# A change to a kernel

A Trainium2 kernel in Tile for eight cores. Each change is traced through the code before it is run; then its result is given, and at the end why.

## The reference

~~~python
import numpy as np
import jax
import jax.numpy as jnp
def _softmax(x, axis=-1):
    return jax.nn.softmax(x, axis=axis)
def _gelu(x):
    return jax.nn.gelu(x, approximate=True)
def _silu(x):
    return jax.nn.silu(x)
def _sigmoid(x):
    return jax.nn.sigmoid(x)
def _layernorm(x, axis=-1, eps=1e-05):
    m = jnp.mean(x, axis=axis, keepdims=True)
    v = jnp.var(x, axis=axis, keepdims=True)
    return (x - m) / jnp.sqrt(v + eps)
def _scatter_add(tgt, idx, src, axis=0):
    return tgt.at[idx].add(src)
def _segment_sum(src, seg, n):
    return jax.ops.segment_sum(src, seg, n)
kernel_name = 'mk_vit_tower_d1_tok_img768_r4_7cfedf'
def setup_float32(seed: int=0):
    np.random.seed(seed)
    _w = jnp.asarray
    def _rec_inputs():
        import jax
        import jax.numpy as jnp
        _rk = jax.random.key(0)
        x = -0.000147625 + 0.999875 * jax.random.normal(jax.random.fold_in(_rk, 1), (64, 12, 224, 224), jnp.float32)
        return x
    x = _rec_inputs()
    def _L0_tok_setup():
        import jax, jax.numpy as jnp
        import numpy as np
        IMG = 224
        PATCH = 16
        EMBED = 192
        C = 12
        B = 64
        key = jax.random.key(0)
        k1, k2 = jax.random.split(key)
        x = jax.random.normal(k1, (B, C, IMG, IMG), dtype=jnp.float32)
        channel_weights = jax.random.normal(k2, (C, EMBED), dtype=jnp.float32)
        return {'x': x, 'channel_weights': channel_weights}
    _L0_tok_all = _L0_tok_setup()
    _L0_tok_in = {k: v for k, v in _L0_tok_all.items() if k in ('channel_weights',)}
    del _L0_tok_all
    def _L0_attn_setup():
        import jax, jax.numpy as jnp
        import numpy as np
        import math
        DIM = 192
        NUM_HEADS = 12
        HEAD_DIM = DIM // NUM_HEADS
        ORDER = 2
        SCALE = HEAD_DIM ** (-0.5)
        key = jax.random.key(0)
        ks = jax.random.split(key, 5)
        B, N, C = (8, 256, DIM)
        x = jax.random.normal(ks[0], (B, N, C), dtype=jnp.float32)
        w_qkv = jax.random.normal(ks[1], (C, 3 * C), dtype=jnp.float32) * C ** (-0.5)
        w_proj = jax.random.normal(ks[2], (C, C), dtype=jnp.float32) * C ** (-0.5)
        b_proj = jax.random.normal(ks[3], (C,), dtype=jnp.float32) * 0.02
        return {'x': x, 'w_qkv': w_qkv, 'w_proj': w_proj, 'b_proj': b_proj}
    _L0_attn_all = _L0_attn_setup()
    _L0_attn_in = {k: v for k, v in _L0_attn_all.items() if k in ('w_qkv', 'w_proj', 'b_proj')}
    del _L0_attn_all
    def _L0_ffn_setup():
        import jax, jax.numpy as jnp
        import numpy as np
        E, C, F, K = (8, 192, 768, 2)
        key = jax.random.key(0)
        k0, k1, k2, k3 = jax.random.split(key, 4)
        B, T = (8, 512)
        return {'x': jax.random.normal(k0, (B, T, C), jnp.float32), 'router_w': jax.random.normal(k1, (E, C), jnp.float32) * 0.02, 'w1': jax.random.normal(k2, (E, C, F), jnp.float32) * 0.02, 'b1': jnp.zeros((E, F), jnp.float32), 'w2': jax.random.normal(k3, (E, F, C), jnp.float32) * 0.02, 'b2': jnp.zeros((E, C), jnp.float32)}
    _L0_ffn_all = _L0_ffn_setup()
    _L0_ffn_in = {k: v for k, v in _L0_ffn_all.items() if k in ('router_w', 'w1', 'b1', 'w2', 'b2')}
    del _L0_ffn_all
    return {'x': x, 'L0_tok_channel_weights': _L0_tok_in['channel_weights'], 'L0_attn_w_qkv': _L0_attn_in['w_qkv'], 'L0_attn_w_proj': _L0_attn_in['w_proj'], 'L0_attn_b_proj': _L0_attn_in['b_proj'], 'L0_ffn_router_w': _L0_ffn_in['router_w'], 'L0_ffn_w1': _L0_ffn_in['w1'], 'L0_ffn_b1': _L0_ffn_in['b1'], 'L0_ffn_w2': _L0_ffn_in['w2'], 'L0_ffn_b2': _L0_ffn_in['b2']}
def reference_float32(x, L0_tok_channel_weights, L0_attn_w_qkv, L0_attn_w_proj, L0_attn_b_proj, L0_ffn_router_w, L0_ffn_w1, L0_ffn_b1, L0_ffn_w2, L0_ffn_b2):
    import jax
    import jax.numpy as jnp
    def _L0_tok_ref(x, channel_weights):
        import jax, jax.numpy as jnp
        import numpy as np
        IMG = 224
        PATCH = 16
        EMBED = 192
        C = 12
        B = 64
        Bb, Cc, H, W = x.shape
        K = PATCH
        n = H // K
        pooled = x.reshape(Bb, Cc, n, K, n, K).sum(axis=(3, 5))
        out = jnp.einsum('bcij,ce->bije', pooled, channel_weights)
        return out.reshape(Bb, n * n, EMBED)
    def _L0_attn_ref(x, w_qkv, w_proj, b_proj):
        import jax, jax.numpy as jnp
        import numpy as np
        import math
        DIM = 192
        NUM_HEADS = 12
        HEAD_DIM = DIM // NUM_HEADS
        ORDER = 2
        SCALE = HEAD_DIM ** (-0.5)
        B, N, C = x.shape
        H, Dh = (NUM_HEADS, HEAD_DIM)
        qkv = (x @ w_qkv).reshape(B, N, 3, H, Dh)
        qkv = jnp.transpose(qkv, (2, 0, 3, 1, 4))
        q, k, v = (qkv[0], qkv[1], qkv[2])
        q = q * SCALE
        qk = jnp.einsum('bhnd,bhmd->bhnm', q, k)
        attn = jnp.ones_like(qk)
        x_power = qk
        for i in range(1, ORDER + 1):
            attn = attn + x_power / math.factorial(i)
            if i < ORDER:
                x_power = x_power * qk
        attn = jax.nn.relu(attn)
        attn = attn / jnp.sum(attn, axis=-1, keepdims=True)
        out = jnp.einsum('bhnm,bhmd->bhnd', attn, v)
        out = jnp.transpose(out, (0, 2, 1, 3)).reshape(B, N, C)
        return out @ w_proj + b_proj
    def _L0_ffn_ref(x, router_w, w1, b1, w2, b2):
        import jax, jax.numpy as jnp
        import numpy as np
        E, C, F, K = (8, 192, 768, 2)
        B, T, Cc = x.shape
        flat = x.reshape(-1, Cc)
        logits = flat @ router_w.T
        probs = jax.nn.softmax(logits.astype(jnp.float32), axis=-1)
        top_w, top_i = jax.lax.top_k(probs, K)
        top_w = (top_w / top_w.sum(-1, keepdims=True)).astype(x.dtype)
        out = jnp.zeros_like(flat)
        for e in range(E):
            w_e = jnp.sum(top_w * (top_i == e), axis=-1)[:, None]
            h = jax.nn.gelu(flat @ w1[e] + b1[e], approximate=False)
            out = out + w_e * (h @ w2[e] + b2[e])
        return out.reshape(B, T, Cc)
    h = _L0_tok_ref(x, L0_tok_channel_weights)
    h = h + _L0_attn_ref(_layernorm(h, axis=-1), L0_attn_w_qkv, L0_attn_w_proj, L0_attn_b_proj)
    h = h + _L0_ffn_ref(_layernorm(h, axis=-1), L0_ffn_router_w, L0_ffn_w1, L0_ffn_b1, L0_ffn_w2, L0_ffn_b2)
    return h
_drawn_inputs = setup_float32
def setup_float32(seed=0):
    import zlib
    import numpy as np
    out = dict(_drawn_inputs(seed))
    spreads = {'L0_ffn_b1': (0.0, 0.8), 'L0_ffn_b2': (0.0, 2.0)}
    factors = {'L0_attn_w_qkv': 8.0,
     'L0_attn_w_proj': 8.0,
     'L0_attn_b_proj': 172.344,
     'L0_ffn_router_w': 8.0,
     'L0_ffn_w1': 8.0,
     'L0_ffn_w2': 8.0}
    for name, (base, spread) in spreads.items():
        noise = np.random.default_rng([zlib.crc32(name.encode()), seed]).standard_normal(out[name].shape)
        drawn = base * np.exp(spread * noise) if base else spread * noise
        out[name] = jnp.asarray(drawn.astype(out[name].dtype))
    for name, factor in factors.items():
        out[name] = (out[name] * factor).astype(out[name].dtype)
    return out
def setup_inputs():
    return {k: jnp.asarray(v).astype(jnp.bfloat16) for k, v in setup_float32(0).items()}
def reference(**inputs):
    out = reference_float32(**{k: v.astype(jnp.float32) for k, v in inputs.items()})
    return jax.tree.map(lambda v: v.astype(jnp.bfloat16), out)
~~~

## The kernel

This version passes the check below.

~~~python
from contextlib import ExitStack
import ml_dtypes
import numpy as np
import concourse.bass as bass
import concourse.tile as tile
from concourse import mybir
from concourse.libnrt import PhysicalAddress, get_dma_mask_from_physical, logical_to_physical_core_id
F32 = mybir.dt.float32
BF = mybir.dt.bfloat16
U32 = mybir.dt.uint32
I32 = mybir.dt.int32
ALU = mybir.AluOpType
ACTF = mybir.ActivationFunctionType
AX = mybir.AxisListType
EARLY = (4, 6)
LAG = 12
SKEW = 6
FIRST = 13
START = tuple(SKEW * i for i in range(8))
NB = 8
P = 98
NH, D, C = 12, 16, 192
E, FF = 8, 768
NS = 3
ND = 6
NX = 14
NT = E * NS + ND + NX
CAP = 13 * 128
ROW = 97
NTOK = 2 * P * NB
WS = 1536
def input_shard_spec():
    return {"x": (("core_a", "core_b", "hbm"), None, None, None)}
def _consts():
    bf = np.zeros((128, 128 + 98 + 128 + 128 + 14 + 14 + 6 + 384 + 85), np.float32)
    bf[:, 0:128] = np.eye(128)
    bf[:98, 128:226] = np.triu(np.ones((98, 98)), 1)
    bf[:, 226:354] = 1.0
    bf[0, 354:482] = 1.0
    p = np.arange(128)
    bf[:112, 482:496] = p[:112, None] // 8 == np.arange(14)[None]
    bf[:112, 496:503] = p[:112, None] // 16 == np.arange(7)[None]
    bf[16:, 503:510] = p[16:, None] // 16 == 1 + np.arange(7)[None]
    bf[:96, 510:516] = p[:96, None] // 16 == np.arange(6)[None]
    bf[12, 516 + 12:900:32] = 1.0
    bf[np.arange(13), 900 + 72 + np.arange(13)] = 1.0
    f = np.zeros((128, 108), np.float32)
    p = np.arange(128)[:, None]
    f[:, 43:51] = np.arange(8)
    f[:, 51:59] = np.arange(8) * CAP
    f[:, 59:72] = np.arange(13) * 128
    f[:, 72:92] = np.arange(20)
    f[:, 104] = np.arange(128)
    f[:, 105] = 1e-5
    f[:, 106] = np.e
    ids = np.zeros((128, NB * 4 + NT + E * NS), np.int32)
    for b in range(NB):
        for u in range(2):
            for k in range(2):
                ids[:98, b * 4 + u * 2 + k] = 2 * (b * 196 + 2 * np.arange(98) + u) + k
    spare = 2 * NTOK + np.arange(128)[:, None] + 128 * np.arange(NT + E * NS)[None]
    ids[:, NB * 4:] = spare
    return bf.astype(ml_dtypes.bfloat16), f, ids
def kernel(tc, ins, outs):
    nc = tc.nc
    out = outs[0]
    x = ins["x"]
    cw = ins["L0_tok_channel_weights"]
    wqkv, wproj, bproj = ins["L0_attn_w_qkv"], ins["L0_attn_w_proj"], ins["L0_attn_b_proj"]
    rw, w1, b1, w2, b2 = (ins["L0_ffn_" + n] for n in ("router_w", "w1", "b1", "w2", "b2"))
    Xd = nc.dram_tensor("xdisp", [E * CAP, ROW], U32, kind="Internal")
    Yd = nc.dram_tensor("ydisp", [2 * NTOK + 128 * (NT + E * NS), C], BF, kind="Internal")
    xsc, ysc, early = [], [], []
    cb, cf, ci = _consts()
    cb_d, cf_d, ci_d = nc.inline_tensor(cb, "cst_b"), nc.inline_tensor(cf, "cst_f"), nc.inline_tensor(ci, "cst_i")
    const = tc.sbuf_pool(name="const", bufs=1)
    with const as cp:
        cbt = cp.tile([128, cb.shape[1]], BF, name="cbt")
        cwb = cp.tile([13, C + 8], BF, name="cwb")
        nc.scalar.dma_start(out=cbt[:], in_=cb_d[:, :])
        nc.scalar.dma_start(out=cwb[0:12, 0:C], in_=cw[:, :])
        nc.scalar.dma_start(out=cwb[12:13, 0:C], in_=bproj[:].unsqueeze(0))
        rwt_s = cp.tile([8, C], BF, name="rwt_s")
        nc.scalar.dma_start(out=rwt_s[:], in_=rw[:, :])
        wq_s = cp.tile([96, 2, 576], BF, name="wq_s")
        nc.scalar.dma_start(out=wq_s[:], in_=wqkv[:, :].rearrange("(e p) n -> p e n", e=2))
        wp_s = cp.tile([96, 2, C + 8], BF, name="wp_s")
        nc.scalar.dma_start(out=wp_s[:, :, 0:C], in_=wproj[:, :].rearrange("(e p) n -> p e n", e=2))
        cft = cp.tile([128, cf.shape[1]], F32, name="cft")
        nc.scalar.dma_start(out=cft[:], in_=cf_d[:, :])
        Agt = cp.tile([13, 3, 128], BF, name="Agt")
        nc.scalar.dma_start(out=Agt[:], in_=cb_d[0:13, 516:900].rearrange("p (g m) -> p g m", g=3))
        cit = cp.tile([128, ci.shape[1]], I32, name="cit")
        nc.scalar.dma_start(out=cit[:], in_=ci_d[:, :])
        spare = []
        for j in range(ND + NX):
            spare.append(cp.tile([128, 1], I32, name=f"spare{j}")[:].bitcast(U32))
            nc.gpsimd.tensor_copy(spare[j].bitcast(I32), cit[:, NB * 4 + j:NB * 4 + j + 1])
        ident, ltri, ones, sel0 = cbt[:, 0:128], cbt[:, 128:226], cbt[:, 226:354], cbt[:, 354:482]
        ind1, indw, mask6 = cbt[0:112, 482:496], cbt[:, 496:510].rearrange("p (v j) -> p v j", v=2), cbt[0:96, 510:516]
        iota8, ecap, iota13, iota20, iotap = (
            cft[:, 43:51], cft[:, 51:59], cft[:, 59:72], cft[:, 72:92], cft[:, 104:105])
        epst, etile = cft[:P, 105:106], cft[:P, 106:107]
        W1 = cp.tile([97, E, WS], BF, name="W1")
        W2 = cp.tile([128, E, WS], BF, name="W2")
        b2b = cp.tile([128, E, C], BF, name="b2b")
        h2 = cp.tile([P, NB, 2, C], F32, name="h2")
        gates = cp.tile([P, NB, 2, 2], F32, name="gates")
        gdl = cp.tile([P, NB, 2], F32, name="gdl")
        NR = 3
        Vp = [cp.tile([P, 2, 4, 32], BF, name=f"Vp{i}") for i in range(NR)]
        phs = [cp.tile([128, 228], BF, name=f"ph{i}") for i in range(NR)]
        pTs = [cp.tile([12, 2, P], BF, name=f"pT{i}") for i in range(2)]
        ats = [cp.tile([P, 2, 160], BF, name=f"at{i}") for i in range(5)]
        PT = [[cp.tile([P, 4 * 392 + 32], BF, name=f"P{i}{g}") for g in range(3)] for i in range(NR)]
        xgT = [cp.tile([97, 2, 128], BF, name=f"xgT{i}") for i in range(3)]
        kbd = cp.tile([96, 2, 6, 32], BF, name="kbd")
        Ss = [cp.tile([P, 8], BF, name=f"S{i}") for i in range(NB + 1)]
        nc.vector.memset(Ss[0][:], 0.0)
        rows_of = cp.tile([128, 8], F32, name="rows_of")
        nc.gpsimd.memset(kbd[:], 0.0)
        for i in range(5):
            nc.gpsimd.memset(ats[i][:, :, 156:160], 1.0)
        for i in range(NR):
            nc.gpsimd.memset(Vp[i][:], 0.0)
            nc.gpsimd.memset(Vp[i][:, :, :, 12:13], 1.0)
            nc.gpsimd.memset(phs[i][:, 196:228], 0.0)
            for g in range(3):
                nc.gpsimd.memset(PT[i][g][:, 1568:1600], 0.0)
        for i in range(3):
            nc.gpsimd.memset(xgT[i][96:97, :, :], 1.0)
        for e in range(E):
            nc.gpsimd.memset(W2[:, e, 1152:1344], 0.0)
        W1f = W1[:].rearrange("p e f -> p (e f)")
        W2f = W2[:].rearrange("p e f -> p (e f)")
        clamp = "the table clamps the expert to 0..7 and the offset to the dispatched rows"
        RT = E * CAP - 128
        ntile, gate_steps = [0], {}
        def make_gates(ys):
            eb = cp.tile([P, 1], F32, name="eb")
            nc.gpsimd.tensor_scalar(out=eb[:], in0=ys[:P, 0:1], scalar1=float(np.float32(np.e)), scalar2=float(np.float32(np.e)), op0=ALU.min, op1=ALU.max)
            nc.gpsimd.tensor_tensor(out=gdl[:], in0=eb[:].unsqueeze(2).to_broadcast([P, NB, 2]), in1=gdl[:], op=ALU.pow)
        def finish_gates(ys):
            one = cp.tile([P, 1], F32, name="one")
            nc.vector.tensor_scalar(out=one[:], in0=ys[:P, 0:1], scalar1=1.0, scalar2=1.0, op0=ALU.min, op1=ALU.max)
            nc.vector.tensor_scalar(out=gates[:, :, :, 0], in0=gdl[:], scalar1=one[:, 0:1], scalar2=None, op0=ALU.add)
            nc.vector.reciprocal(gates[:, :, :, 0], gates[:, :, :, 0])
            nc.vector.tensor_tensor(out=gates[:, :, :, 1], in0=gdl[:], in1=gates[:, :, :, 0], op=ALU.mult)
        def table_regs(engine, lo, n, top):
            _, regs = nc.values_load_multi_w_load_instructions(
                ot[0:1, lo:lo + n], engines=[engine], min_val=0, max_val=top, skip_runtime_bounds_check_because=clamp)
            return regs
        def gather(row, mask=None):
            xg32 = eg.tile([128, ROW], U32, tag="xg", name="xg")
            ld = nc.sync.dma_start(out=xg32[:], in_=Xd[row, :])
            ix = xg32[:, 96:97]
            if mask is not None:
                ix = spare[ntile[0]]
                ntile[0] += 1
            return xg32, ix, mask, ld
        def expert_tile(j, gathered, wreg, e, ek, up_of, tp_of, yp_of, late):
            xg32, ix, mask, _ = gathered
            xg = xg32[:].bitcast(BF)
            tp = tp_of(j)
            for h in range(2):
                nc.tensor.transpose(out=tp[:, h, :], in_=xg[:, h * 96:(h + 1) * 96], identity=ident)
            xt = xgT[j % 3]
            nc.vector.tensor_copy(xt[0:96, :, :], tp[:])
            yield
            w1e = W1f[:, bass.ds(wreg, 2 * FF)] if e is None else W1[:, e, :]
            wa = w1e.rearrange("p (t a n r) -> p t a r n", t=2, a=3, r=2)
            hT = ek.tile([128, 6, 128], BF, tag="hT", name="hT", bufs=3)
            up = up_of(j)
            for m in range(6):
                nc.tensor.matmul(up[:, m, :], lhsT=wa[:, 0, m // 2, m % 2, :], rhs=xt[0:97, 0, :], start=True, stop=False)
                nc.tensor.matmul(up[:, m, :], lhsT=wa[0:96, 1, m // 2, m % 2, :], rhs=xt[0:96, 1, :], start=False, stop=True)
            if mask is not None:
                nc.vector.copy_predicated(out=ix, mask=mask, data=xg32[:, 96:97])
            nc.scalar.activation(out=hT[:], in_=up[:], func=ACTF.Gelu)
            yield
            yp = yp_of(j)
            w2e = W2f[:, bass.ds(wreg, 1344)] if e is None else W2[:, e, 0:1344]
            wd = w2e.rearrange("p (m c) -> p m c", c=C)
            ys = ek.tile([128, C], BF, tag="ys", name="ys")
            if e is None:
                nc.tensor.matmul(yp[:], lhsT=sel0, rhs=wd[:, 6, :], start=True, stop=False)
            for m in range(6):
                nc.tensor.matmul(yp[:], lhsT=hT[:, m, :], rhs=wd[:, m, :], start=m == 0 and e is not None, stop=m == 5)
            if e is None:
                nc.vector.tensor_copy(ys[:], yp[:])
            else:
                nc.vector.tensor_tensor(out=ys[:], in0=yp[:], in1=b2b[:, e, :], op=ALU.add)
            if j in gate_steps:
                gate_steps.pop(j)(ys)
            if late is None:
                send(ix, ys)
            else:
                late.append((ix, ys))
        def send(ix, ys):
            sct = nc.gpsimd.indirect_dma_start(
                out=Yd[:, :], out_offset=bass.IndirectOffsetOnAxis(ap=ix[:, 0:1], axis=0),
                in_=ys[:], in_offset=None)
            for o_ in ysc:
                tc.declare_no_dep(sct.ins, o_.ins, reason="rows of distinct pairs")
            ysc.append(sct)
        def run_experts(tiles, ek, up_of, tp_of, yp_of, ahead=8, late=None):
            flow, todo, gq, j = [], list(tiles), [], 0
            while todo or gq or flow:
                while todo and len(gq) < ahead:
                    g_, wreg, e = todo.pop(0)
                    gq.append((g_ if len(g_) == 4 else gather(*g_), wreg, e))
                if gq:
                    flow.append(expert_tile(j, *gq.pop(0), ek, up_of, tp_of, yp_of, late))
                    j += 1
                for g_ in flow[::-1]:
                    try:
                        next(g_)
                    except StopIteration:
                        flow.remove(g_)
                yield
        with tc.sbuf_pool(name="ek", bufs=16) as ek, \
                tc.sbuf_pool(name="eg", bufs=24) as eg, \
                tc.psum_pool(name="ppp", bufs=1) as ppp, \
                tc.psum_pool(name="mp", bufs=3) as mp, \
                ExitStack() as four:
          scp = four.enter_context(tc.psum_pool(name="scp", bufs=1))
          pooled = ppp.tile([128, 512], F32, name="pooled")
          scores = scp.tile([128, 4, 512], F32, name="scores")
          def up_of(j):
            return upp.tile([128, 6, 128], F32, tag="up", name="up")
          def early_tp(j):
            return pooled[0:96, 0:128].bitcast(BF).rearrange("p (h n) -> p h n", h=2)
          def early_yp(j):
            return mp.tile([128, C], F32, tag="m", name="yp")
          with tc.sbuf_pool(name="xp", bufs=6) as xp, \
                tc.sbuf_pool(name="wk", bufs=3) as wk, \
                tc.sbuf_pool(name="su", bufs=1) as su:
            Gw = cp.tile([12, 36], BF, name="Gw")
            zt = su.tile([128, E * NS * ROW], U32, name="zt")
            nc.gpsimd.memset(zt[:], 0)
            nc.gpsimd.tensor_copy(zt[:].rearrange("p (s w) -> p s w", w=ROW)[:, :, 96].bitcast(I32), cit[:, NB * 4 + NT:])
            wpj = cp.tile([85, 2, C + 8], BF, name="wpj")
            def fold_weights():
                def centred(src, n, name):
                    st = su.tile([n, 6], F32, name=name + "st")
                    mv = su.tile([n, 2], F32, name=name + "mv")
                    dst = su.tile([n, C], BF, name=name)
                    nc.vector.bn_stats(out=st[:], in_=src)
                    nc.vector.bn_aggr(out=mv[:], in_=st[:])
                    nc.vector.tensor_scalar(out=dst[:], in0=src, scalar1=mv[:, 0:1], scalar2=None, op0=ALU.subtract)
                    return dst
                cwc = centred(cwb[0:13, 0:C], 13, "cwc")
                rwc = centred(rwt_s[:], 8, "rwc")
                cps_ = mp.tile([96, 2, 3, 16], BF, tag="m", name="cTps")
                for e in range(2):
                    ch = slice(e * 96, e * 96 + 96)
                    nc.tensor.transpose(out=cps_[:, e, 0, 0:13], in_=cwb[0:13, ch], identity=ident[:13, :13])
                    nc.tensor.transpose(out=cps_[:, e, 1, 0:13], in_=cwc[:, ch], identity=ident[:13, :13])
                    nc.tensor.transpose(out=cps_[:, e, 2, 0:8], in_=rwc[:, ch], identity=ident[:8, :8])
                cT = su.tile([96, 2, 3, 16], BF, name="cT")
                nc.vector.tensor_copy(cT[:, :, 0:2, 0:13], cps_[:, :, 0:2, 0:13])
                nc.vector.tensor_copy(cT[:, :, 2, 0:8], cps_[:, :, 2, 0:8])
                gps = mp.tile([12, 12], F32, tag="m", name="gps")
                for e in range(2):
                    nc.tensor.matmul(gps[:], lhsT=cT[:, e, 1, 0:12], rhs=cT[:, e, 1, 0:12], start=e == 0, stop=e == 1)
                nc.vector.tensor_copy(Gw[:, 0:12], ident[0:12, 0:12])
                nc.vector.tensor_scalar(out=Gw[:, 12:24], in0=gps[:], scalar1=1.0 / C, scalar2=None, op0=ALU.mult)
                nc.vector.scalar_tensor_tensor(out=Gw[:, 24:36], in0=gps[:], scalar=1.0 / C, in1=Gw[:, 12:24],
                                               op0=ALU.mult, op1=ALU.subtract)
                yield
                qkv = mp.tile([96, 6, 12], F32, tag="m", name="qkvps")
                for i in range(6):
                    for e in range(2):
                        nc.tensor.matmul(qkv[:, i, :], lhsT=wq_s[:, e, 96 * i:96 * i + 96], rhs=cT[:, e, 1, 0:12],
                                         start=e == 0, stop=e == 1)
                qT = su.tile([96, 2, 12], BF, name="qT")
                nc.vector.tensor_scalar(out=qT[:], in0=qkv[:, 0:2, :], scalar1=0.25, scalar2=None, op0=ALU.mult)
                vbd = su.tile([96, 2, 85], BF, name="vbd")
                nc.vector.memset(vbd[:, :, 72:85], 0.0)
                mk = mask6.unsqueeze(2).to_broadcast([96, 6, 12])
                for e in range(2):
                    nc.vector.tensor_tensor(out=kbd[:, e, :, 0:12], in0=qkv[:, 2 + e, :].unsqueeze(1).to_broadcast([96, 6, 12]),
                                            in1=mk, op=ALU.mult)
                for e in range(2):
                    nc.vector.tensor_tensor(out=vbd[:, e, 0:72].rearrange("p (h c) -> p h c", h=6), in0=qkv[:, 4 + e, :].unsqueeze(1).to_broadcast([96, 6, 12]),
                                            in1=mk, op=ALU.mult)
                aps = mp.tile([12, 2, 6, 32], F32, tag="m", name="aps")
                for e in range(2):
                    nc.tensor.matmul(aps[:, e].rearrange("p h c -> p (h c)"), lhsT=qT[:, e, :],
                                     rhs=kbd[:, e].rearrange("p h c -> p (h c)"), start=True, stop=True)
                nc.vector.tensor_copy(Agt[0:12].rearrange("p g (s c) -> p (g s) c", c=32)[:, :, 0:12],
                                      aps[:].rearrange("p e h c -> p (e h) c")[:, :, 0:12])
                yield
                wtp = mp.tile([96, 2, 2, 96], BF, tag="m", name="wtp")
                for k in range(2):
                    for e in range(2):
                        nc.tensor.transpose(out=wtp[:, k, e, :], in_=wp_s[:, e, 96 * k:96 * k + 96], identity=ident[:96, :96])
                wpT = su.tile([96, 2, 2, 96], BF, name="wpT")
                nc.scalar.activation(out=wpT[:], in_=wtp[:], func=ACTF.Copy)
                rps = mp.tile([96, 3, 8], F32, tag="m", name="rps")
                for e in range(2):
                    for k in range(2):
                        nc.tensor.matmul(rps[:, e, :], lhsT=wpT[:, k, e, :], rhs=cT[:, k, 2, 0:8], start=k == 0, stop=k == 1)
                for k in range(2):
                    nc.tensor.matmul(rps[0:13, 2, :], lhsT=cT[:, k, 0, 0:13], rhs=cT[:, k, 2, 0:8], start=k == 0, stop=k == 1)
                nc.vector.tensor_copy(wp_s[:, :, C:C + 8], rps[:, 0:2, :])
                nc.vector.tensor_copy(cwb[:, C:C + 8], rps[0:13, 2, :])
                mps = mp.tile([85, 2, C + 8], F32, tag="m", name="mps")
                for e in range(2):
                    nc.tensor.matmul(mps[:, e, :], lhsT=vbd[:, e], rhs=wp_s[:, e, :], start=True, stop=e == 0)
                nc.tensor.matmul(mps[:, 1, :], lhsT=cbt[0:13, 900:985], rhs=cwb[:], start=False, stop=True)
                nc.vector.tensor_copy(wpj[:], mps[:])
            def transpose_tokens(src_of, dst):
                pt_ = mp.tile([85, 2, 196], BF, tag="m", name="tps")
                for u in range(2):
                    for e in range(2):
                        nc.tensor.transpose(out=pt_[:, e, u * P:(u + 1) * P], in_=src_of(u, e),
                                            identity=ident[:P, :P])
                nc.scalar.activation(out=dst, in_=pt_[:], func=ACTF.Copy)
            def load_image(b):
                xts = []
                for hf in range(2):
                    xt = xp.tile([112, 6, 2, 224], BF, tag="x", name="xt")
                    nc.sync.dma_start(out=xt[:], in_=x[b, 6 * hf:6 * hf + 6].rearrange("c (p r) w -> p c r w", r=2))
                    xts.append(xt)
                if b == 2:
                    nc.sync.dma_start(out=Xd[:, :].rearrange("(e c) w -> e (c w)", e=E)[:, 0:128 * NS * ROW]
                                      .rearrange("e (p w) -> p e w", p=128),
                                      in_=zt[:].rearrange("p (e w) -> p e w", e=E))
                load_experts(b)
                return xts
            def image(b):
                xts = load_image(b)
                qp = pooled[:, 0:336].rearrange("p (v i c) -> p v i c", v=2, i=14)
                for c in range(12):
                    for v in range(2):
                        for r in range(2):
                            nc.tensor.matmul(qp[:, v, :, c], lhsT=xts[c // 6][:, c % 6, r, 96 * v:96 * v + 128], rhs=ind1,
                                             start=r == 0, stop=r == 1)
                    if c == 5:
                        yield
                qs = wk.tile([128, 2, 14, 12], BF, tag="qs", name="qs")
                nc.vector.tensor_copy(qs[:], qp)
                yield
                yield
                yield
                pp = mp.tile([12, 14, 14], F32, tag="m", name="pp")
                for i in range(14):
                    for v in range(2):
                        nc.tensor.matmul(pp[:, i, 7 * v:7 * v + 7], lhsT=qs[:, v, i, :], rhs=indw[:, v, :], start=True, stop=True)
                pT = pTs[b % 2]
                nc.vector.tensor_copy(pT[0:12, :, :], pp[:].rearrange("p i j -> p (i j)").rearrange("p (n u) -> p u n", u=2))
                yield
                yield
                tk = mp.tile([P, 2, 36], F32, tag="m", name="tk")
                for u in range(2):
                    nc.tensor.matmul(tk[:, u, :], lhsT=pT[0:12, u, :], rhs=Gw[:], start=True, stop=True)
                ts_ = wk.tile([P, 2, 36], F32, tag="ts", name="ts")
                nc.vector.tensor_copy(ts_[:], tk[:])
                pr = wk.tile([P, 2, 2, 12], F32, tag="pr", name="pr")
                nc.vector.tensor_tensor(out=pr[:], in0=ts_[:, :, 12:36].rearrange("p u (v c) -> p u v c", v=2),
                                        in1=ts_[:, :, 0:12].unsqueeze(2).to_broadcast([P, 2, 2, 12]), op=ALU.mult)
                rs = wk.tile([P, 2], F32, tag="rs", name="rs")
                nc.vector.tensor_reduce(out=rs[:], in_=pr[:].rearrange("p u v c -> p u (v c)"), axis=AX.X, op=ALU.add)
                nc.scalar.activation(out=rs[:], in_=rs[:], func=ACTF.Sqrt, bias=epst, scale=1.0)
                nc.vector.reciprocal(rs[:], rs[:])
                vp = Vp[b % NR]
                for u in range(2):
                    nc.vector.tensor_scalar(out=vp[:, u, :, 0:12], in0=ts_[:, u, 0:12].unsqueeze(1).to_broadcast([P, 4, 12]),
                                            scalar1=rs[:, u:u + 1], scalar2=None, op0=ALU.mult)
                vs_ = wk.tile([P, 13], BF, tag="vs_", name="vs_", bufs=5)
                nc.gpsimd.tensor_tensor(out=vs_[:], in0=vp[:, 0, 0, 0:13], in1=vp[:, 1, 0, 0:13], op=ALU.add)
                at = ats[b % 5]
                nc.gpsimd.tensor_copy(at[:, :, 144:156], ts_[:, :, 0:12])
                yield
                yield
                yield
                yield
                vT = mp.tile([128, 2, P], BF, tag="m", name="vT")
                for u in range(2):
                    nc.tensor.transpose(out=vT[:, u, :], in_=vp[:, u].rearrange("p s c -> p (s c)"), identity=ident[:P, :P])
                ph = phs[b % NR]
                nc.vector.tensor_copy(ph[:, 0:196], vT[:].rearrange("p u n -> p (u n)"))
                yield
                bq = wk.tile([128, 3, 196], BF, tag="bq", name="bq")
                b0 = mp.tile([128, 2, 196], F32, tag="m", name="b0")
                b1_ = mp.tile([128, 196], F32, tag="m", name="b1_")
                for g in range(3):
                    nc.tensor.matmul(b0[:, g, :] if g < 2 else b1_[:], lhsT=Agt[:, g, :], rhs=ph[0:13, 0:196], start=True, stop=True)
                nc.vector.tensor_copy(bq[:, 0:2, :], b0[:])
                nc.scalar.activation(out=bq[:, 2, :], in_=b1_[:], func=ACTF.Copy)
                yield
                yield
                pts = PT[b % NR]
                for g in range(3):
                    for kt in range(2):
                        half = scores[:, :, kt * 256:kt * 256 + 196]
                        for s in range(4):
                            nc.tensor.matmul(half[:, s, :], lhsT=ph[32 * s:32 * s + 32, kt * P:kt * P + 128],
                                             rhs=bq[32 * s:32 * s + 32, g, :], start=True, stop=True)
                        nc.scalar.activation(out=pts[g][:, 784 * kt:784 * kt + 784].rearrange("p (s n) -> p s n", s=4),
                                             in_=half[:P], func=ACTF.Square)
                        yield
                yield
                av = mp.tile([128, 2, 156], F32, tag="m", name="av")
                vo = [vp[:, kt].rearrange("p s c -> p (s c)")[:, 0:13] for kt in range(2)]
                nc.tensor.matmul(av[:].rearrange("p u (h d) -> p (u h) d", d=13), lhsT=ones[:P, :],
                                 rhs=vs_[:].unsqueeze(1).to_broadcast([P, 2 * NH, 13]),
                                 start=True, stop=False, skip_group_check=True)
                for u in range(2):
                    for h in range(NH):
                        for kt in range(2):
                            nc.tensor.matmul(av[:, u, h * 13:(h + 1) * 13],
                                             lhsT=pts[h // 4][:, kt * 784 + (h % 4) * 196 + u * P:kt * 784 + (h % 4) * 196 + u * P + 128],
                                             rhs=vo[kt], start=False, stop=(h == NH - 1 and kt == 1),
                                             skip_group_check=True)
                    if u == 0:
                        yield
                avv = av[:P].rearrange("p u (h d) -> p (u h) d", d=13)
                rec = wk.tile([P, 24], F32, tag="rec", name="rec")
                nc.vector.reciprocal(rec[:], avv[:, :, 12])
                nc.vector.tensor_tensor(out=at[:, :, 0:144].rearrange("p u (h d) -> p u h d", h=NH),
                                        in0=avv[:, :, 0:12].rearrange("p (u h) d -> p u h d", u=2),
                                        in1=rec[:].rearrange("p (u h) -> p u h", u=2).unsqueeze(3).to_broadcast([P, 2, NH, 12]), op=ALU.mult)
                yield
                yield
                aT = wk.tile([85, 2, 196], BF, tag="aT", name="aT")
                transpose_tokens(lambda u, e: at[:, u, e * 72:e * 72 + 85], aT[:])
                yield
                yield
                yield
                pj = mp.tile([P, 2, C + 8], F32, tag="m", name="pj")
                for u in range(2):
                    for e, k in ((0, 72), (1, 85)):
                        nc.tensor.matmul(pj[:, u, :], lhsT=aT[0:k, e, u * P:(u + 1) * P], rhs=wpj[0:k, e, :], start=e == 0, stop=e == 1)
                lg = pj[:, :, C:C + 8]
                xw32 = wk.tile([P, 2, 2, ROW], U32, tag="xw", name="xw")
                xw = xw32[:].bitcast(BF)
                mx = wk.tile([P, 2, 8], F32, tag="mx", name="mx")
                ix = wk.tile([P, 2, 8], U32, tag="ix", name="ix")
                for u in range(2):
                    nc.vector.max(out=mx[:, u, :], in_=lg[:, u, :])
                    nc.vector.max_index(out=ix[:, u, :], in_max=mx[:, u, :], in_values=lg[:, u, :])
                ef = wk.tile([P, 2, 2], F32, tag="ef", name="ef")
                nc.vector.tensor_copy(ef[:], ix[:, :, 0:2])
                oh = wk.tile([P, 4, 8], F32, tag="oh", name="oh")
                nc.vector.tensor_tensor(out=oh[:], in0=iota8[:P, :].unsqueeze(1).to_broadcast([P, 4, 8]),
                                        in1=ef[:].rearrange("p u k -> p (u k)").unsqueeze(2).to_broadcast([P, 4, 8]),
                                        op=ALU.is_equal)
                oc = wk.tile([P, 2, 8], BF, tag="oc", name="oc")
                ohv = oh[:].rearrange("p (u k) e -> p u k e", k=2)
                nc.vector.tensor_tensor(out=oc[:], in0=ohv[:, :, 0, :], in1=ohv[:, :, 1, :], op=ALU.add)
                S = Ss[b]
                nc.vector.tensor_tensor(out=Ss[b + 1][:], in0=S[:], in1=oc[:, 0, :], op=ALU.add)
                nc.vector.tensor_tensor(out=Ss[b + 1][:], in0=Ss[b + 1][:], in1=oc[:, 1, :], op=ALU.add)
                st = wk.tile([P, 2, 6], F32, tag="st", name="st")
                mv = wk.tile([P, 2, 2], F32, tag="mv", name="mv")
                rs2 = wk.tile([P, 2], F32, tag="rs2", name="rs2")
                for u in range(2):
                    nc.vector.bn_stats(out=st[:, u, :], in_=pj[:, u, 0:C])
                    nc.vector.bn_aggr(out=mv[:, u, :], in_=st[:, u, :])
                if b < 6:
                    nc.scalar.activation(out=rs2[:], in_=mv[:, :, 1], func=ACTF.Sqrt, bias=epst, scale=1.0)
                    nc.vector.reciprocal(rs2[:], rs2[:])
                else:
                    nc.vector.tensor_scalar(out=rs2[:], in0=mv[:, :, 1], scalar1=1e-5, scalar2=None, op0=ALU.add)
                    var, t2 = wk.tile([P, 2], F32, tag="var", name="var"), wk.tile([P, 2], F32, tag="t2", name="t2")
                    nc.vector.tensor_copy(var[:], rs2[:])
                    nc.vector.tensor_scalar(out=t2[:].bitcast(I32), in0=var[:].bitcast(I32), scalar1=1, scalar2=None,
                                            op0=ALU.logical_shift_right)
                    nc.vector.tensor_scalar(out=rs2[:].bitcast(I32), in0=t2[:].bitcast(I32), scalar1=-1.0,
                                            scalar2=float(0x5f3759df), op0=ALU.mult, op1=ALU.add)
                    for _ in range(3):
                        nc.vector.tensor_tensor(out=t2[:], in0=rs2[:], in1=rs2[:], op=ALU.mult)
                        nc.vector.scalar_tensor_tensor(out=t2[:], in0=t2[:], scalar=-0.5, in1=var[:], op0=ALU.mult, op1=ALU.mult)
                        nc.vector.scalar_tensor_tensor(out=rs2[:], in0=t2[:], scalar=1.5, in1=rs2[:], op0=ALU.add, op1=ALU.mult)
                nc.scalar.activation(out=h2[:, b, :, :], in_=pj[:, :, 0:C], func=ACTF.Copy)
                for u in range(2):
                    nc.vector.tensor_scalar(out=xw[:, u, 0, 0:C], in0=pj[:, u, 0:C], scalar1=mv[:, u, 0:1],
                                            scalar2=rs2[:, u:u + 1], op0=ALU.subtract, op1=ALU.mult)
                nc.gpsimd.tensor_copy(xw32[:, :, :, 96].bitcast(I32),
                                      cit[:P, b * 4:b * 4 + 4].rearrange("p (u k) -> p u k", u=2))
                nc.gpsimd.tensor_copy(xw[:, :, 1, 0:C], xw[:, :, 0, 0:C])
                for _ in range(4 if b == NB - 1 else 5):
                    yield
                rk = mp.tile([P, 2, 8], F32, tag="m", name="rk")
                nc.tensor.matmul(rk[:, 0, :], lhsT=ltri[:P, :P], rhs=oc[:, 0, :], start=True, stop=False)
                nc.tensor.matmul(rk[:, 0, :], lhsT=ones[:P, :P], rhs=S[:], start=False, stop=True)
                nc.tensor.matmul(rk[:, 1, :], lhsT=ltri[:P, :P], rhs=oc[:, 1, :], start=True, stop=False)
                nc.tensor.matmul(rk[:, 1, :], lhsT=ones[:P, :P], rhs=oc[:, 0, :], start=False, stop=False)
                nc.tensor.matmul(rk[:, 1, :], lhsT=ones[:P, :P], rhs=S[:], start=False, stop=True)
                if b == NB - 1:
                    cps = mp.tile([128, 8], F32, tag="m", name="cps")
                    nc.tensor.matmul(cps[:], lhsT=ones[:P, :128], rhs=Ss[NB][:], start=True, stop=True)
                    nc.vector.tensor_copy(rows_of[:], cps[:])
                if b + 1 in EARLY:
                    top = 128.0 * (1 + EARLY.index(b + 1))
                    cb5 = mp.tile([P, 8], F32, tag="m", name="cb5")
                    nc.tensor.matmul(cb5[:], lhsT=ones[:P, :P], rhs=Ss[b + 1][:], start=True, stop=True)
                    gap = wk.tile([P, 8], F32, tag="gap", name="gap")
                    nc.vector.tensor_scalar(out=gap[:], in0=cb5[:], scalar1=-1.0, scalar2=top, op0=ALU.mult, op1=ALU.add)
                    nc.vector.scalar_tensor_tensor(out=gap[:], in0=gap[:], scalar=0.0, in1=ident[:P, 0:1].to_broadcast([P, 8]),
                                                   op0=ALU.max, op1=ALU.mult)
                    nc.vector.tensor_tensor(out=Ss[b + 1][:], in0=Ss[b + 1][:], in1=gap[:], op=ALU.add)
                rr = wk.tile([P, 2, 8], F32, tag="rr", name="rr")
                nc.vector.tensor_tensor(out=rr[:], in0=rk[:], in1=ecap[:P, :].unsqueeze(1).to_broadcast([P, 2, 8]), op=ALU.add)
                pm = wk.tile([P, 2, 2, 8], F32, tag="pm", name="pm")
                nc.vector.tensor_tensor(out=pm[:], in0=ohv, in1=rr[:].unsqueeze(2).to_broadcast([P, 2, 2, 8]), op=ALU.mult)
                posi = wk.tile([P, 4], U32, tag="posi", name="posi")
                pos = wk.tile([P, 4], F32, tag="pos", name="pos")
                nc.vector.tensor_reduce(out=pos[:], in_=pm[:].rearrange("p u k e -> p (u k) e"), axis=AX.X, op=ALU.add)
                nc.vector.tensor_copy(posi[:], pos[:])
                for k in range(2):
                    for u in range(2):
                        j = u * 2 + k
                        sct = nc.gpsimd.indirect_dma_start(
                            out=Xd[:, :], out_offset=bass.IndirectOffsetOnAxis(ap=posi[:, j:j + 1], axis=0),
                            in_=xw32[:, u, k, :], in_offset=None)
                        for o_ in xsc + early:
                            tc.declare_no_dep(sct.ins, o_.ins, reason="rows of distinct slots")
                        xsc.append(sct)
                nc.gpsimd.tensor_tensor(out=gdl[:, b, :], in0=mx[:, :, 1], in1=mx[:, :, 0], op=ALU.subtract)
                nc.gpsimd.tensor_tensor(out=gdl[:, b, :], in0=gdl[:, b, :], in1=rs2[:], op=ALU.mult)
            def load_experts(b):
                if b == 3:
                    nc.sync.dma_start(out=W1[0:96, :, 0:FF], in_=w1[:, 0:96, :].rearrange("e c f -> c e f"))
                elif b == 4:
                    nc.sync.dma_start(out=W1[96:97, :, 0:FF], in_=b1[:, :].unsqueeze(0))
                    nc.sync.dma_start(out=W1[0:96, :, FF:2 * FF], in_=w1[:, 96:192, :].rearrange("e c f -> c e f"))
                elif b >= 5:
                    m2 = b - 5
                    nc.sync.dma_start(
                        out=W2[:, :, m2 * 384:(m2 + 1) * 384],
                        in_=w2[:, m2 * 256:(m2 + 1) * 256, :].rearrange("e (p r) c -> p e (r c)", r=2))
                if b == 7:
                    nc.sync.dma_start(out=W2[0:1, :, 1152:1344], in_=b2[:, :].unsqueeze(0))
                    nc.sync.dma_start(out=b2b[:], in_=b2[:, :].unsqueeze(0).to_broadcast([128, E, C]))
            fold = fold_weights()
            flow = []
            nxt, tick = 0, 0
            upp, late = None, []
            ready, pend, active, count = [], [], [], [0]
            def tiles_step():
                if pend:
                    g_, e = pend.pop(0)
                    active.append(expert_tile(count[0], g_, None, e, ek, up_of, early_tp, early_yp, late))
                    count[0] += 1
                for g_ in active[::-1]:
                    try:
                        next(g_)
                    except StopIteration:
                        active.remove(g_)
            with tc.manual_schedule(engines={mybir.EngineType.PE, mybir.EngineType.Pool}):
                while nxt < NB or flow:
                    if nxt < NB and tick >= START[nxt]:
                        flow.append([0, image(nxt), nxt])
                        nxt += 1
                    if tick in (START[-1] + 24, START[-1] + 26):
                        for _ in range(min(3, len(late))):
                            send(*late.pop(0))
                    for f_ in sorted(flow, key=lambda f_: not FIRST <= f_[0] < FIRST + 6):
                        try:
                            next(f_[1])
                            f_[0] += 1
                        except StopIteration:
                            flow.remove(f_)
                            if f_[2] + 1 in EARLY:
                                t = EARLY.index(f_[2] + 1)
                                rows_ = [slice(e * CAP + 128 * t, e * CAP + 128 * t + 128) for e in range(E)]
                                got = [gather(r_) for r_ in rows_]
                                early.extend(g_[3] for g_ in got)
                                ready.append((tick + LAG, [(got[e], e) for e in range(E)]))
                    if ready and tick >= ready[0][0]:
                        pend.extend(ready.pop(0)[1])
                    if tick == START[-1] + FIRST + 6:
                        four.close()
                        upp = four.enter_context(tc.psum_pool(name="upp", bufs=2))
                    if upp is not None:
                        tiles_step()
                    if tick in (1, 6, 11):
                        next(fold, None)
                    tick += 1
                while ready:
                    pend.extend(ready.pop(0)[1])
                while pend or active:
                    while late:
                        send(*late.pop(0))
                    tiles_step()
                while late:
                    send(*late.pop(0))
            tb = cp.tile([128, 8 * 8 + 24 + 80 + 20 * 8 * 3 + 20 * 12], F32, name="tb")
            o = [0]
            def tt(*shape):
                n = int(np.prod(shape))
                ap = tb[:, o[0]:o[0] + n]
                o[0] += n
                return ap.rearrange("p (a b) -> p a b", b=shape[1]) if len(shape) == 2 else ap
            NJ = ND + NX
            cnt, dcnt, ntl, tend, zer, cmp_ = tt(8), tt(8), tt(8), tt(8), tt(8), tt(8)
            nc.vector.tensor_copy(cnt, rows_of[:])
            nc.vector.memset(zer, 0.0)
            gt = tt(8, 13 - NS)
            nc.vector.tensor_tensor(out=gt, in0=cnt.unsqueeze(2).to_broadcast([128, 8, 13 - NS]),
                                    in1=iota13[:, NS:13].unsqueeze(1).to_broadcast([128, 8, 13 - NS]), op=ALU.is_gt)
            nc.vector.tensor_reduce(out=ntl, in_=gt, axis=AX.X, op=ALU.add)
            nc.vector.tensor_tensor_scan(out=tend, data0=ntl, data1=zer, initial=0.0, op0=ALU.add, op1=ALU.add)
            nc.vector.tensor_tensor(out=dcnt[:, 0:7], in0=cnt[:, 1:8], in1=cnt[:, 0:7], op=ALU.subtract)
            nc.vector.tensor_scalar(out=dcnt[:, 7:8], in0=cnt[:, 7:8], scalar1=-1.0, scalar2=None, op0=ALU.mult)
            G, Gn, Gd = tt(NJ, 8), tt(NJ, 8), tt(NJ, 8)
            nc.vector.tensor_tensor(out=G, in0=iota20.unsqueeze(2).to_broadcast([128, NJ, 8]),
                                    in1=tend.unsqueeze(1).to_broadcast([128, NJ, 8]), op=ALU.is_ge)
            nc.vector.tensor_tensor(out=Gn, in0=G, in1=ntl.unsqueeze(1).to_broadcast([128, NJ, 8]), op=ALU.mult)
            nc.vector.tensor_tensor(out=Gd, in0=G, in1=dcnt.unsqueeze(1).to_broadcast([128, NJ, 8]), op=ALU.mult)
            ej, ts, nd = tt(NJ), tt(NJ), tt(NJ)
            nc.vector.tensor_reduce(out=ej, in_=G, axis=AX.X, op=ALU.add)
            nc.vector.tensor_reduce(out=ts, in_=Gn, axis=AX.X, op=ALU.add)
            nc.vector.tensor_reduce(out=nd, in_=Gd, axis=AX.X, op=ALU.add)
            kj, off = tt(NJ), tt(NJ)
            nc.vector.tensor_tensor(out=kj, in0=iota20, in1=ts, op=ALU.subtract)
            vm = cp.tile([128, NJ], U32, name="vm")
            cj, hi, lb, va, vb = tt(NJ), tt(NJ), tt(NJ), tt(NJ), tt(NJ)
            nc.vector.tensor_scalar(out=cj, in0=nd, scalar1=cnt[:, 0:1], scalar2=None, op0=ALU.add)
            nc.vector.tensor_scalar(out=ej, in0=ej, scalar1=7.0, scalar2=None, op0=ALU.min)
            nc.vector.tensor_scalar(out=kj, in0=kj, scalar1=float(12 - NS), scalar2=float(NS), op0=ALU.min, op1=ALU.add)
            nc.vector.tensor_scalar(out=kj, in0=kj, scalar1=128.0, scalar2=None, op0=ALU.mult)
            nc.vector.tensor_scalar(out=off, in0=cj, scalar1=-128.0, scalar2=0.0, op0=ALU.add, op1=ALU.max)
            nc.vector.tensor_tensor(out=off, in0=off, in1=kj, op=ALU.min)
            nc.vector.tensor_tensor(out=hi, in0=cj, in1=off, op=ALU.subtract)
            nc.vector.tensor_tensor(out=lb, in0=kj, in1=off, op=ALU.subtract)
            ot = cp.tile([128, 2 * NJ + 1], I32, name="ot")
            nc.vector.scalar_tensor_tensor(out=ot[:, 0:NJ], in0=ej, scalar=float(CAP), in1=off, op0=ALU.mult, op1=ALU.add)
            nc.vector.tensor_scalar(out=ot[:, NJ:2 * NJ], in0=ej, scalar1=float(WS), scalar2=None, op0=ALU.mult)
            nc.vector.tensor_copy(ot[:, 2 * NJ:2 * NJ + 1], tend[:, 7:8])
            nc.vector.tensor_tensor(out=va, in0=hi, in1=iotap.to_broadcast([128, NJ]), op=ALU.is_gt)
            nc.vector.tensor_tensor(out=vb, in0=lb, in1=iotap.to_broadcast([128, NJ]), op=ALU.is_le)
            nc.vector.tensor_tensor(out=vm[:], in0=va, in1=vb, op=ALU.mult)
          rows = table_regs(mybir.EngineType.SP, 0, ND, RT)
          wofs = table_regs(mybir.EngineType.PE, NJ, ND, (E - 1) * WS)
          bank = [mp.tile([128, 512], F32, tag="m", name="bank") for _ in range(3)]
          def tp_of(j):
            return (pooled if j % 2 else bank[2])[0:96, 0:128].bitcast(BF).rearrange("p (h n) -> p h n", h=2)
          def yp_of(j):
            return bank[j % 2][:, 0:C]
          tiles = [((slice(e * CAP + 128 * t, e * CAP + 128 * t + 128),), None, e) for e in range(E) for t in range(len(EARLY), NS)]
          dyn = [((bass.ds(rows[j], 128), vm[:, j:j + 1]), wofs[j], None) for j in range(ND)]
          order = tiles[:4]
          for j in range(ND):
            order += [dyn[j]] + tiles[4 + j:5 + j]
          gate_steps.update({2: make_gates, 7: finish_gates})
          with tc.manual_schedule(engines={mybir.EngineType.PE}):
            for _ in run_experts(order, ek, up_of, tp_of, yp_of):
                pass
        ovf = nc.values_load(ot[0:1, 2 * NJ:2 * NJ + 1], min_val=0, max_val=NJ,
                             skip_runtime_bounds_check_because="a sum of eight tile counts")
        with tc.If(ovf > ND):
            rows = table_regs(mybir.EngineType.SP, ND, NX, RT)
            wofs = table_regs(mybir.EngineType.PE, NJ + ND, NX, (E - 1) * WS)
            with tc.sbuf_pool(name="xk", bufs=4) as ek, \
                    tc.sbuf_pool(name="xg", bufs=10) as eg, \
                    tc.psum_pool(name="xu", bufs=2) as upp, \
                    tc.psum_pool(name="xt", bufs=2) as tpp, \
                    tc.psum_pool(name="xy", bufs=2) as ypp, \
                    tc.manual_schedule(engines={mybir.EngineType.PE}):
                more = [((bass.ds(rows[j], 128), vm[:, ND + j:ND + j + 1]), wofs[j], None) for j in range(NX)]
                for _ in run_experts(more, ek, lambda j: upp.tile([128, 6, 128], F32, tag="up", name="up"),
                                     lambda j: tpp.tile([96, 2, 128], BF, tag="t", name="tp"),
                                     lambda j: ypp.tile([128, C], F32, tag="y", name="yp"), ahead=6):
                    pass
        with tc.sbuf_pool(name="fin", bufs=1) as fp:
            NC_ = 8
            BC = NB // NC_
            every = fp.tile([P, NC_, 7, BC, 2 * C], BF, name="every")
            fins = [fp.tile([P, BC, 2, C], BF, name=f"fin{i}") for i in range(NC_)]
            Yv = Yd[0:2 * NTOK, :].rearrange("(b p u k) c -> p b u k c", b=NB, u=2, k=2)
            for b in range(NB):
                yt = fp.tile([P, 2, 2, C], BF, name=f"yt{b}")
                nc.sync.dma_start(out=yt[:], in_=Yv[:, b])
                for u in range(2):
                    tmp = fp.tile([P, C], F32, name=f"tmp{b}{u}")
                    nc.vector.scalar_tensor_tensor(out=tmp[:], in0=yt[:, u, 0, :], scalar=gates[:, b, u, 0:1],
                                                   in1=h2[:, b, u, :], op0=ALU.mult, op1=ALU.add)
                    nc.vector.scalar_tensor_tensor(out=fins[b // BC][:, b % BC, u, :], in0=yt[:, u, 1, :],
                                                   scalar=gates[:, b, u, 1:2], in1=tmp[:], op0=ALU.mult, op1=ALU.add)
            og = out[:, :, :].rearrange("(r b) (p u) e -> p r b (u e)", r=8, u=2)
            fvs = [f_[:].rearrange("p b u c -> p b (u c)") for f_ in fins]
            with tc.collective(replica_groups=[list(range(8))], shared_outs=[every[:]], sems=NC_) as cc:
                recvs = cc.sems
                for arm in tc.SwitchCoreId([mybir.EngineType.Pool, mybir.EngineType.SP]):
                    r = arm.logical % 8
                    base = arm.logical - r
                    p0 = PhysicalAddress.from_phys(logical_to_physical_core_id(base, arm.node_id_4), node_id=arm.node_id_4)
                    if r == 0:
                        cc.wait_entry_barrier(synchronizes=[every[:]])
                        tot = 0
                        for s in range(1, 8):
                            mk = get_dma_mask_from_physical(logical_to_physical_core_id(base + s, arm.node_id_4), p0.phys)
                            tot += bin(mk).count("1")
                        for c in range(NC_):
                            bs = slice(c * BC, (c + 1) * BC)
                            nc.sync.dma_start(out=og[:, 0, bs], in_=fvs[c])
                            cc.wait_inc(recvs[c], tot, acquire=[every[:, c]])
                            nc.sync.dma_start(out=og[:, 1:8, bs], in_=every[:, c])
                    else:
                        mk = get_dma_mask_from_physical(arm.pa.phys, p0.phys)
                        for c in range(NC_):
                            cc.remote_dma(every[:, c, r - 1], fvs[c], remote_sem=recvs[c], pid=p0.pnc, routing_id=p0.rid, dma_engine_mask=mk)
~~~

## The check

Each version is built for the chip and then run in the instruction-level simulator with its race detector on. The run must end, and the outputs must be finite and agree with the reference within bounds. A version can fail by a data race, a semaphore race, a deadlock, NaN or inf, wrong values, a read of memory that it has not written, or a refusal by the build. The simulator fills memory that was never written with NaN and refuses most reads of bytes that still belong to an earlier tile. Tile gives a tile its slot at its first write; tiles of one tag take their slots in the order in which the code first writes them, while other ready work may be reordered; a deadlock over slots is found when the kernel is built.

## Change 1, to the kernel above

~~~diff
--- before.py
+++ after.py
@@ -22,8 +22,8 @@
 NH, D, C = 12, 16, 192
 E, FF = 8, 768
 NS = 3
-ND = 6
-NX = 14
+ND = 2
+NX = 18
 NT = E * NS + ND + NX
 CAP = 13 * 128
 ROW = 97
~~~

### Trace

1. The diff has one hunk.
 - `ND = 6` becomes 2. It sets the dynamic tiles of the main run, the `rows`/`wofs` register loads, `dyn`, `order`, the test `ovf > ND` and the `vm` offset.
 - `NX = 14` becomes 18. It sets the register loads, the `more` list and the `vm` columns of the conditional run.
 - `NT`, `NJ` and the `spare` list depend on both.

2. Do any shapes move? `NT = 24 + ND + NX` is 24+20 = 44 before and 24+2+18 = 44 after. `NJ` stays 20, so `iota20`, `tb`, `ot` (41 columns), `vm` (20 columns) and `Yd` are unchanged. `spare` has 20 entries, and `ntile` reaches 2 in the main run and 20 after the conditional one. No index leaves its range.

3. Table slices: `table_regs(SP, 0, ND, RT)` reads columns 0..1, and the conditional call starts at `ND` = 2 and reads 2..19. For PE they are `NJ` = 20..21, then 22..39. `vm[:, ND + j:ND + j + 1]` covers 2..19. The two runs together cover all 20 dynamic tiles once. Register totals per engine remain 2+18 = 20, equal to 6+14. No new limit is visible in the printed lines.

4. PSUM of the conditional run: `xu` has two buffers of 6·128·4 = 3072 bytes, two banks each, so 4 banks. `xt` takes 2 and `xy` takes 2, so 8 banks in all. This does not depend on `NX`. `eg` has 10 slots against `ahead=6`, and each tile retires after its generator ends, so 18 trips rotate as 14 did.

5. Gate steps: `gate_steps.update({2: make_gates, 7: finish_gates})` needs main-run tiles numbered 2 and 7. Is the run long enough? With `order = tiles[:4]` (4 entries) and two trips of the loop at two entries each, the length is 8, so j runs 0..7. Step 7 is the last tile, and `gates` does get written.

6. Does `order` still hold every static tile? `tiles` has `e in range(8)`, `t in range(len(EARLY), NS)` = {2}, so 8 entries, one for rows 256..383 of each expert. `order = tiles[:4]` takes experts 0..3. The loop line is `order += [dyn[j]] + tiles[4 + j:5 + j]`.
 - j=0: dyn[0], tiles[4].
 - j=1: dyn[1], tiles[5]. The loop ends.
 With six trips, j=2 and j=3 added tiles[6] and tiles[7], and j=4,5 added empty slices. Now the tiles of experts 6 and 7 are never appended.

7. Could another run cover rows 256..383 of experts 6 and 7? Early tiles use `128 * t` with t = 0 and 1, rows 0..255. Dynamic tiles count `cnt > iota13[:, NS:13]`, that is beyond 384. Each valid lane must satisfy `lb <= iotap`, where `lb = kj - off` and `kj` is at least 3·128 = 384; lanes below that row are masked to a `spare` destination. So the dynamic path discards these rows even when its window overlaps them.

8. Are those rows occupied? After image 5 (`b + 1 = 6`, second entry of `EARLY`) the gap code uses `top = 256` and raises each expert's count to at least 256. Images 6 and 7 therefore place every pair at slots 256 or above. These are 2·196·2 = 784 pairs over eight experts, so some reach experts 6 and 7 and their first ones fall in rows 256..383 unless the earlier count already reached 384. About 294 pairs per expert come from six images, so the window is normally filled, partly or wholly.

9. Consequence: `send` is the only writer of `Yd`, through indices carried in column 96 of `Xd`. The pairs in those rows get no write. `Yd` is an `Internal` tensor without any clearing; the zero fill `zt` goes to `Xd` only. At the end `nc.sync.dma_start(out=yt[:], in_=Yv[:, b])` reads all 2·1568 rows, the missing ones included. Never-written memory holds NaN in this simulator. Then `scalar_tensor_tensor` multiplies `yt` by `gates` and adds `h2`, so NaN reaches `fins` and the output.

10. Ordering check: the final loads come after all sends on the `Yd` tensor, and `ysc` waives ordering only between scatters of distinct pairs. `ovf > 2` merely runs more tiles in the conditional block. Neither gives a race.

11. Weighing: the lost tiles 6 and 7 are certain at build time and independent of schedule. Nothing found earlier stops the build. The forecast is NaN from unwritten `Yd` rows, in the output; a report worded as an unwritten read would be the next likeliest form of the same fault.

Verdict before the run: it produces NaN or inf (chance of passing: 3 in 100).

### Result

The version produced NaN or inf.

~~~text
concourse.bass_interp.WorkerFailure: Worker process crashed during simulation: 1 (exit code 1), 2 (exit code 1), 3 (exit code 1), 4 (exit code 1), 5 (exit code 1), 6 (exit code 1), 7 (exit code 1), 8 (exit code 1)
Worker 1 raised bass_rust.NonfiniteError: ydisp has 4224 nan elements, 5.612244897959184%
(The other workers' errors are in this exception's `raised`, and on stderr.)
~~~

## Trying a fix

Step 6 holds, and step 9 holds as to the unwritten `Yd` rows: `ydisp has 4224 nan elements` is 22 unwritten rows of 192, and 5.61% makes the read 392 rows, one image's `Yv[:, b]`. The repair must append `tiles[6]` and `tiles[7]` while `ND` stays 2; two static tiles per trip do so.

~~~diff
--- before.py
+++ after.py
@@ -646,5 +646,5 @@
           order = tiles[:4]
           for j in range(ND):
-            order += [dyn[j]] + tiles[4 + j:5 + j]
+            order += [dyn[j]] + tiles[4 + 2 * j:6 + 2 * j]
           gate_steps.update({2: make_gates, 7: finish_gates})
           with tc.manual_schedule(engines={mybir.EngineType.PE}):
~~~

Trip 0 adds tiles 4 and 5, trip 1 adds 6 and 7, so all eight static tiles run and every pair is sent. The main run has 10 tiles, fewer than the original 14, so gate steps 2 and 7 are reached and no slot count grows. The remaining risk is the conditional block, now entered whenever more than two dynamic tiles are counted, whose faults the NaN could have hidden. Its windows, masks and spare rows add up, so a pass is expected. Chance of passing: 88 in 100.

The patched version passed the check.

The pass confirms that the two missing static tiles were the whole fault on these inputs. Nothing printed shows whether any core counted more than two dynamic tiles and entered the conditional block, so the pass alone does not show that the slices, masks and register loads of that block work with `ND = 2`. The patched version was not run on a chip. The patch cures the fault and gives up no part of the change. Its slices hold two static tiles per trip, so `ND = 1` would drop the last two again. No other place needs mending.

## Why change 1 failed

The deciding rule comes from the code: every row of `Xd` that holds a pair must lie in a tile that is run, because `send` is the only writer of `Yd` and nothing clears `Yd`. Before the change, six trips left room for all four static tiles beyond `tiles[:4]`, with two empty slices to spare.

On a chip the harm would be real too, by the code: the two tiles are never computed, so the affected tokens combine leftover memory in place of an expert's output. That run was not made.

The trace in hindsight. The forecast was right, by the real cause. Step 6 decided it by running the loop for two trips; step 7 closed the dynamic path and step 9 named the unwritten `Yd` rows.

Step 9 is false in "NaN reaches `fins` and the output", as is step 11 in "in the output": the run stopped on `ydisp`, before any output was reported.

Step 8's "normally filled" rested on an even split, 6·392/8 = 294 pairs per expert, which is an estimate; the run settles that at least one of the two windows held real pairs. Step 10 found no second fault, and the patched version ran without one.

To carry over. When a count that also drives the interleaving of a second list is reduced, write out the merged list and check that every entry of the second list is still in it, as the slice bounds drop the rest silently.
